# A change to a kernel

A Trainium2 kernel in Tile for eight cores. Each change is traced through the code before it is run; then its result is given, and at the end why.

## The reference

~~~python
import numpy as np
import jax
import jax.numpy as jnp
def _softmax(x, axis=-1):
    return jax.nn.softmax(x, axis=axis)
def _gelu(x):
    return jax.nn.gelu(x, approximate=True)
def _silu(x):
    return jax.nn.silu(x)
def _sigmoid(x):
    return jax.nn.sigmoid(x)
def _layernorm(x, axis=-1, eps=1e-05):
    m = jnp.mean(x, axis=axis, keepdims=True)
    v = jnp.var(x, axis=axis, keepdims=True)
    return (x - m) / jnp.sqrt(v + eps)
def _scatter_add(tgt, idx, src, axis=0):
    return tgt.at[idx].add(src)
def _segment_sum(src, seg, n):
    return jax.ops.segment_sum(src, seg, n)
kernel_name = 'mk_cond_resid_d2_seqx_r8_57bb48'
def setup_float32(seed: int=0):
    np.random.seed(seed)
    _w = jnp.asarray
    def _rec_inputs():
        import jax
        import jax.numpy as jnp
        _rk = jax.random.key(0)
        x = -0.0002071 + 1 * jax.random.normal(jax.random.fold_in(_rk, 1), (128, 32, 128), jnp.float32)
        _lenS = 32 - jax.random.randint(jax.random.fold_in(_rk, 7), (128,), 0, max(1, 32 // 4) + 1, jnp.int32)
        _lenS2 = 32 - jax.random.randint(jax.random.fold_in(_rk, 8), (128,), 0, max(1, 32 // 4) + 1, jnp.int32)
        cond_8 = jax.random.uniform(jax.random.fold_in(_rk, 11), (128, 8), jnp.float32, 0.0, 0.983423)
        return (x, cond_8)
    x, cond_8 = _rec_inputs()
    def _L0_cond_setup():
        import jax, jax.numpy as jnp
        import numpy as np
        R = 16
        ALPHA = 32.0
        SCALING = ALPHA / R
        key = jax.random.key(0)
        ks = jax.random.split(key, 6)
        B, T, C, O, E = (16, 1500, 128, 128, 8)
        x = jax.random.normal(ks[0], (B, T, C), dtype=jnp.float32)
        w = jax.random.uniform(ks[1], (B, E), dtype=jnp.float32)
        W_base = jax.random.normal(ks[2], (O, C), dtype=jnp.float32) * 0.02
        b_base = jax.random.normal(ks[3], (O,), dtype=jnp.float32) * 0.02
        As = jax.random.normal(ks[4], (E, R, C), dtype=jnp.float32) * 0.02
        Bs = jax.random.normal(ks[5], (E, O, R), dtype=jnp.float32) * 0.02
        return {'x': x, 'w': w, 'W_base': W_base, 'b_base': b_base, 'As': As, 'Bs': Bs}
    _L0_cond_all = _L0_cond_setup()
    _L0_cond_in = {k: v for k, v in _L0_cond_all.items() if k in ('W_base', 'b_base', 'As', 'Bs')}
    del _L0_cond_all
    def _L1_cond_setup():
        import jax, jax.numpy as jnp
        import numpy as np
        TOP_K = 2
        NUM_MOE_LAYERS = 12
        def _gemma_mlp(x, gate_w, up_w, down_w):
            g = jnp.einsum('bsh,hi->bsi', x, gate_w)
            u = jnp.einsum('bsh,hi->bsi', x, up_w)
            return jnp.einsum('bsi,ih->bsh', jax.nn.gelu(g, approximate=True) * u, down_w)
        key = jax.random.key(0)
        ks = jax.random.split(key, 8)
        B, S, H, I, E = (32, 32, 128, 512, 8)
        std = 0.02
        return {'x': jax.random.normal(ks[0], (B, S, H), jnp.float32), 'router_logits': jax.random.normal(ks[1], (B, E), jnp.float32), 'skill_gate': jax.random.normal(ks[2], (E, H, I), jnp.float32) * std, 'skill_up': jax.random.normal(ks[3], (E, H, I), jnp.float32) * std, 'skill_down': jax.random.normal(ks[4], (E, I, H), jnp.float32) * std, 'shared_gate': jax.random.normal(ks[5], (H, I), jnp.float32) * std, 'shared_up': jax.random.normal(ks[6], (H, I), jnp.float32) * std, 'shared_down': jax.random.normal(ks[7], (I, H), jnp.float32) * std}
    _L1_cond_all = _L1_cond_setup()
    _L1_cond_in = {k: v for k, v in _L1_cond_all.items() if k in ('skill_gate', 'skill_up', 'skill_down', 'shared_gate', 'shared_up', 'shared_down')}
    del _L1_cond_all
    return {'x': x, 'cond_8': cond_8, 'L0_cond_W_base': _L0_cond_in['W_base'], 'L0_cond_b_base': _L0_cond_in['b_base'], 'L0_cond_As': _L0_cond_in['As'], 'L0_cond_Bs': _L0_cond_in['Bs'], 'L1_cond_skill_gate': _L1_cond_in['skill_gate'], 'L1_cond_skill_up': _L1_cond_in['skill_up'], 'L1_cond_skill_down': _L1_cond_in['skill_down'], 'L1_cond_shared_gate': _L1_cond_in['shared_gate'], 'L1_cond_shared_up': _L1_cond_in['shared_up'], 'L1_cond_shared_down': _L1_cond_in['shared_down']}
def reference_float32(x, cond_8, L0_cond_W_base, L0_cond_b_base, L0_cond_As, L0_cond_Bs, L1_cond_skill_gate, L1_cond_skill_up, L1_cond_skill_down, L1_cond_shared_gate, L1_cond_shared_up, L1_cond_shared_down):
    import jax
    import jax.numpy as jnp
    def _L0_cond_ref(x, w, W_base, b_base, As, Bs):
        import jax, jax.numpy as jnp
        import numpy as np
        R = 16
        ALPHA = 32.0
        SCALING = ALPHA / R
        out = jnp.einsum('btc,oc->bto', x, W_base) + b_base
        h = jnp.einsum('btc,erc->bter', x, As)
        lora = jnp.einsum('bter,eor,be->bto', h, Bs, w)
        return out + lora * SCALING
    def _L1_cond_ref(x, router_logits, skill_gate, skill_up, skill_down, shared_gate, shared_up, shared_down):
        import jax, jax.numpy as jnp
        import numpy as np
        TOP_K = 2
        NUM_MOE_LAYERS = 12
        def _gemma_mlp(x, gate_w, up_w, down_w):
            g = jnp.einsum('bsh,hi->bsi', x, gate_w)
            u = jnp.einsum('bsh,hi->bsi', x, up_w)
            return jnp.einsum('bsi,ih->bsh', jax.nn.gelu(g, approximate=True) * u, down_w)
        B = x.shape[0]
        E = skill_gate.shape[0]
        rw = jax.nn.softmax(router_logits.astype(jnp.float32), axis=-1)
        w, sel = jax.lax.top_k(rw, TOP_K)
        w = w / w.sum(axis=-1, keepdims=True)
        w = w.astype(x.dtype)
        scale = 1.0 / NUM_MOE_LAYERS
        w = scale * w + (1.0 - scale) * jax.lax.stop_gradient(w)
        dense_w = jnp.zeros((B, E), x.dtype).at[jnp.arange(B)[:, None], sel].add(w)
        def step(acc, params):
            g, u, d, we = params
            return (acc + we[:, None, None] * _gemma_mlp(x, g, u, d), None)
        out, _ = jax.lax.scan(step, jnp.zeros_like(x), (skill_gate, skill_up, skill_down, dense_w.T))
        out = out + _gemma_mlp(x, shared_gate, shared_up, shared_down)
        return out
    x = x + _L0_cond_ref(x, cond_8, L0_cond_W_base, L0_cond_b_base, L0_cond_As, L0_cond_Bs)
    x = x + _L1_cond_ref(x, cond_8, L1_cond_skill_gate, L1_cond_skill_up, L1_cond_skill_down, L1_cond_shared_gate, L1_cond_shared_up, L1_cond_shared_down)
    return x
_drawn_inputs = setup_float32
def setup_float32(seed=0):
    import zlib
    import numpy as np
    out = dict(_drawn_inputs(seed))
    spreads = {}
    factors = {'L0_cond_b_base': 2.833,
     'L1_cond_skill_gate': 6.463,
     'L1_cond_skill_up': 6.396,
     'L1_cond_skill_down': 6.392,
     'L1_cond_shared_gate': 4.607,
     'L1_cond_shared_up': 4.525,
     'L1_cond_shared_down': 4.523}
    for name, (base, spread) in spreads.items():
        noise = np.random.default_rng([zlib.crc32(name.encode()), seed]).standard_normal(out[name].shape)
        drawn = base * np.exp(spread * noise) if base else spread * noise
        out[name] = jnp.asarray(drawn.astype(out[name].dtype))
    for name, factor in factors.items():
        out[name] = (out[name] * factor).astype(out[name].dtype)
    return out
def setup_inputs():
    return {k: jnp.asarray(v).astype(jnp.bfloat16) for k, v in setup_float32(0).items()}
def reference(**inputs):
    out = reference_float32(**{k: v.astype(jnp.float32) for k, v in inputs.items()})
    return jax.tree.map(lambda v: v.astype(jnp.bfloat16), out)
~~~

## The kernel

This version passes the check below.

~~~python
from contextlib import ExitStack
import ml_dtypes
import numpy as np
import concourse.bass as bass
import concourse.tile as tile
from concourse import mybir
from concourse.dve_ops import TENSOR_TENSOR_REDUCE
from concourse.libnrt import PhysicalAddress
from concourse.masks import make_identity
from concourse.replica_groups import get_dma_mask_from_physical, logical_to_physical_core_id
BF = mybir.dt.bfloat16
F32 = mybir.dt.float32
I32 = mybir.dt.int32
U32 = mybir.dt.uint32
U16 = mybir.dt.uint16
ACT = mybir.ActivationFunctionType
ALU = mybir.AluOpType
AX = mybir.AxisListType
ET = mybir.EngineType
R8 = ("core_b", "core_a", "hbm")
SLOT = [0, 1, 4, 5, 2, 3, 6, 7]
def input_shard_spec():
    return {"x": (R8, None, None), "cond_8": (R8, None)}
def _table():
    t = np.zeros((16, 321), np.float32)
    t[:, 177:193] = np.eye(16)
    for s in range(16):
        t[s, 0:128] = 16.0 * ((np.arange(128) % 16) == s)
        t[s, 128:144] = s < np.arange(16)
        t[s, 128 + s] = -100.0
        t[s, 144] = s
        t[s, 193:321] = (np.arange(128) // 8) == s
    t[:, 145:153] = np.arange(8)
    t[:, 153:161] = 16 * np.arange(8) + 100
    t[:, 161:177] = np.arange(16) - 100
    return t.astype(ml_dtypes.bfloat16)
def kernel(tc: tile.TileContext, ins: dict, outs: list) -> None:
    nc = tc.nc
    out = outs[0]
    x, cond = ins["x"], ins["cond_8"]
    table = nc.inline_tensor(_table(), name="route_table")
    with (
        tc.sbuf_pool(name="const", bufs=1) as cp,
        tc.sbuf_pool(name="wts", bufs=1) as wp,
        tc.sbuf_pool(name="act", bufs=1) as ap,
        tc.sbuf_pool(name="work", bufs=5) as kp,
        tc.psum_pool(name="pg", bufs=3) as pg,
        tc.psum_pool(name="pu", bufs=3) as pu,
        tc.psum_pool(name="py", bufs=2) as py,
        tc.manual_schedule(),
        ExitStack() as es,
    ):
        xtok = ap.tile([128, 4, 128], BF, name="xtok")
        nc.sync.dma_start(out=xtok[:].rearrange("p j f -> p (j f)"),
                          in_=x[:, :, :].rearrange("s t f -> (s t f)").rearrange("(p f) -> p f", p=128))
        as_ = cp.tile([128, 128], BF, name="as_")
        nc.sync.dma_start(out=as_[:], in_=ins["L0_cond_As"][:, :, :].rearrange("e r c -> (e r) c"))
        cond16 = cp.tile([16, 8], BF, name="cond16")
        nc.scalar.dma_start(out=cond16[:], in_=cond[:, :])
        bs = cp.tile([128, 8, 16], BF, name="bs")
        nc.scalar.dma_start(out=bs[:], in_=ins["L0_cond_Bs"][:, :, :].rearrange("e o r -> o e r"))
        nc.scalar.preload_act_table(ACT.Gelu_apprx_tanh)
        ct = cp.tile([16, 321], BF, name="ct")
        nc.gpsimd.dma_start(out=ct[:], in_=table[:, :])
        wb = cp.tile([128, 128], BF, name="wb")
        nc.gpsimd.dma_start(out=wb[:], in_=ins["L0_cond_W_base"][:, :])
        bb = cp.tile([128, 1], BF, name="bb")
        nc.gpsimd.dma_start(out=bb[:], in_=ins["L0_cond_b_base"][:].rearrange("(p o) -> p o", o=1))
        ident = cp.tile([128, 128], BF, name="ident")
        make_identity(nc, ident[:])
        sg = wp.tile([128, 512], BF, name="sg")
        su = wp.tile([128, 512], BF, name="su")
        sd = wp.tile([128, 4, 128], BF, name="sd")
        WG = [wp.tile([128, 2, 512], BF, name=f"wg{j}") for j in range(4)]
        WU = [wp.tile([128, 2, 512], BF, name=f"wu{j}") for j in range(4)]
        WD = [wp.tile([128, 2, 4, 128], BF, name=f"wd{j}") for j in range(4)]
        def ldg(t, n, j):
            nc.sync.dma_start(out=t[j][:], in_=ins[n][2 * j:2 * j + 2].rearrange("e h i -> h e i"))
        def ldd(j):
            (nc.gpsimd if j == 3 else nc.sync).dma_start(out=WD[j][:].rearrange("p e c h -> p e (c h)"),
                              in_=ins["L1_cond_skill_down"][2 * j:2 * j + 2].rearrange("e (p c) h -> p e (c h)", c=4))
        nc.sync.dma_start(out=sg[:], in_=ins["L1_cond_shared_gate"][:, :])
        ldg(WG, "L1_cond_skill_gate", 0)
        nc.sync.dma_start(out=su[:], in_=ins["L1_cond_shared_up"][:, :])
        ldg(WU, "L1_cond_skill_up", 0)
        ldd(0)
        for j in range(1, 4):
            ldg(WG, "L1_cond_skill_gate", j)
            ldg(WU, "L1_cond_skill_up", j)
            if j < 3:
                ldd(j)
        zz = cp.tile([128, 512], BF, name="zz")
        nc.vector.memset(zz[:], 0.0)
        oneb = cp.tile([16, 128], BF, name="oneb")
        nc.vector.memset(oneb[:], 1.0)
        ci = [cp.tile([128, 2], U16, name=f"ci{b}") for b in range(4)]
        for t in ci[2:]:
            nc.vector.memset(t[:], 0)
        xbuf = ap.tile([128, 1024 + 512 + 1024], BF, name="xbuf")
        nc.gpsimd.memset(xbuf[:, 0:1024].bitcast(F32), 0.0)
        nc.gpsimd.memset(xbuf[:, 1536:2560].bitcast(F32), 0.0)
        nc.gpsimd.dma_start(out=sd[:], in_=ins["L1_cond_shared_down"][:, :].rearrange("(p c) h -> p c h", c=4))
        x1T = xbuf[:, 1024:1536]
        ypad0 = ap.tile([128, 1056], BF, name="ypad0")
        yr = [ap.tile([128, m * 32], BF, name=f"y{b}") for b, m in enumerate((65, 34, 17, 17))]
        ypad1 = ap.tile([128, 1056], BF, name="ypad1")
        nc.vector.memset(ypad0[:].bitcast(F32), 0.0)
        nc.vector.memset(yr[0][:].bitcast(F32), 0.0)
        PIECES = [(1, 1, 0), (4, 2, 0), (2, 2, 0), (6, 2, 0), (1, 1, 1), (4, 2, 1), (2, 2, 1), (6, 2, 1)]
        got = [ap.tile([128, m, 256], BF, name=f"got{s0}{h}") for s0, m, h in PIECES]
        wm = pu.tile([128, 512], F32, name="wm", tag="u")
        def warm(n, w=512):
            for i in range(n):
                nc.tensor.matmul(wm[:, 0:w], lhsT=zz[:, 0:128], rhs=zz[:, 0:w], start=True, stop=True)
        warm(5)
        regs = {}
        for en, vs in ((nc.tensor, (1,)), (nc.scalar, (1,)), (nc.vector, (1,))):
            regs[en.engine] = {v: en.to_reg(v) for v in vs}
        cf = cp.tile([16, 8], F32, name="cf")
        nc.vector.tensor_copy(cf[:], cond16[:])
        crep = cp.tile([16, 8, 16], BF, name="crep")
        nc.vector.tensor_copy(crep[:], cond16[:].unsqueeze(2).to_broadcast([16, 8, 16]))
        m8 = cp.tile([16, 8], F32, name="m8")
        nc.vector.max(out=m8[:], in_=cf[:])
        ix = cp.tile([16, 8], U32, name="ix")
        nc.vector.max_index(out=ix[:], in_max=m8[:], in_values=cf[:])
        tps = [pg.tile([128, 2, 128], BF, name=f"tp{i}", tag="g") for i in range(2)]
        tqa = pg.tile([128, 128], BF, name="tqa", tag="g")
        pr = py.tile([128, 512], F32, name="pr", tag="y")
        main = [py.tile([128, 2, 128], F32, name="main0", tag="y")]
        l0w = [cp.tile([128, 128], BF, name=f"l0w{i}") for i in range(3)]
        xTt = [ap.tile([128, 2, 128], BF, name=f"xT{i}") for i in range(2)]
        xTh = [t[:].rearrange("p j t -> p (j t)") for t in xTt]
        for j in range(2):
            nc.tensor.transpose(tps[0][:, j, :], xtok[:, j, :], ident[:])
        nc.tensor.transpose(tqa[:], as_[:], ident[:])
        for j in range(2):
            nc.tensor.transpose(tps[1][:, j, :], xtok[:, 2 + j, :], ident[:])
        nc.tensor.matmul(pr[:, 16:32], lhsT=crep[:].rearrange("s e r -> s (e r)"), rhs=ident[0:16, 0:16], start=True, stop=True)
        def l0_x(j):
            nc.tensor.matmul(main[0][:, j, :], lhsT=xtok[:, j, :], rhs=ident[:], start=(j == 0), stop=False, skip_group_check=True)
        l0_x(0)
        nc.vector.tensor_copy(xTt[0][:], tps[0][:])
        nc.scalar.copy(l0w[0][:], tqa[:])
        nc.scalar.copy(xTt[1][:], tps[1][:])
        w2 = cp.tile([128, 16], F32, name="w2")
        nc.vector.tensor_scalar_mul(w2[:], pr[:, 16:32], 2.0)
        ixr = cp.tile([16, 2], F32, name="ixr")
        nc.vector.tensor_copy(ixr[:], ix[:, 0:2])
        ixf = cp.tile([16, 2], F32, name="ixf")
        nc.vector.tensor_tensor(out=ixf[:, 0:1], in0=ixr[:, 0:1], in1=ixr[:, 1:2], op=ALU.min)
        nc.vector.tensor_tensor(out=ixf[:, 1:2], in0=ixr[:, 0:1], in1=ixr[:, 1:2], op=ALU.max)
        tqw = pu.tile([128, 128], BF, name="tqw", tag="u")
        ph = [pu.tile([128, 512], F32, name=f"ph{i}", tag="u") for i in range(2)]
        tqb = pg.tile([128, 128], BF, name="tqb", tag="g")
        main.append(pg.tile([128, 2, 128], F32, name="main1", tag="g"))
        for i in range(2):
            nc.tensor.matmul(ph[i][:, 0:256], lhsT=l0w[0][:], rhs=xTh[i], start=True, stop=True)
            if i == 0:
                nc.tensor.transpose(tqw[:], wb[:], ident[:])
                nc.scalar.copy(l0w[1][:], tqw[:])
        l0_x(1)
        nc.tensor.transpose(tqb[:], bs[:].rearrange("o e r -> o (e r)"), ident[:])
        nc.scalar.copy(l0w[2][:], tqb[:])
        hts = [ap.tile([128, 2, 16, 8], BF, name=f"hts{i}") for i in range(2)]
        def lora(i):
            nc.vector.tensor_tensor(out=hts[i][:], in0=ph[i][:, 0:256].rearrange("p (j s t) -> p j s t", j=2, t=8),
                                    in1=w2[:].unsqueeze(1).unsqueeze(3).to_broadcast([128, 2, 16, 8]), op=ALU.mult)
        lora(0)
        lt = cp.tile([16, 2], F32, name="lt")
        mk = cp.tile([16, 2, 8], BF, name="mk")
        nc.vector.tensor_tensor(out=mk[:], in0=ct[:, 145:153].unsqueeze(1).to_broadcast([16, 2, 8]),
                                in1=ixf[:].unsqueeze(2).to_broadcast([16, 2, 8]), op=ALU.is_equal)
        lora(1)
        nc.vector.tensor_tensor(out=lt[:, 0:1], in0=ixr[:, 0:1], in1=ixr[:, 1:2], op=ALU.is_lt)
        mm = cp.tile([16, 8], BF, name="mm")
        nc.gpsimd.tensor_add(mm[:], mk[:, 0, :], mk[:, 1, :])
        d01 = cp.tile([16, 2], F32, name="d01")
        nc.gpsimd.tensor_sub(d01[:, 0:1], m8[:, 0:1], m8[:, 1:2])
        nc.gpsimd.tensor_sub(d01[:, 1:2], m8[:, 1:2], m8[:, 0:1])
        nc.gpsimd.tensor_scalar(out=lt[:, 1:2], in0=lt[:, 0:1], scalar1=2.0, scalar2=-1.0, op0=ALU.mult, op1=ALU.add)
        dd = cp.tile([16, 2], F32, name="dd")
        nc.gpsimd.tensor_scalar(out=dd[:], in0=d01[:], scalar1=lt[:, 1:2], scalar2=None, op0=ALU.mult)
        for i in range(2):
            nc.tensor.matmul(main[i][:].rearrange("p j t -> p (j t)"), lhsT=l0w[1][:], rhs=xTh[i], start=(i == 1), stop=False, skip_group_check=True)
        bbf = cp.tile([128, 1], F32, name="bbf")
        nc.scalar.copy(bbf[:], bb[:])
        x1h = x1T.rearrange("p (t h j) -> p h j t", h=2, j=2)
        def l0_end(i):
            nc.tensor.matmul(main[i][:].rearrange("p j t -> p (j t)"), lhsT=l0w[2][:], rhs=hts[i][:].rearrange("p j s t -> p (j s t)"),
                             start=False, stop=True, skip_group_check=True)
        l0_end(0)
        nc.scalar.activation(out=x1h[:, 0], in_=main[0][:], func=ACT.Identity, bias=bbf[:], scale=1.0)
        th = cp.tile([16, 2], F32, name="th")
        nc.scalar.activation(out=th[:], in_=dd[:], func=ACT.Tanh, scale=0.5)
        wk = cp.tile([16, 3], BF, name="wk")
        nc.gpsimd.tensor_scalar(out=wk[:, 0:2], in0=th[:], scalar1=0.5, scalar2=0.5, op0=ALU.mult, op1=ALU.add)
        w6 = cp.tile([16, 2], F32, name="w6")
        nc.gpsimd.tensor_tensor(out=w6[:], in0=wk[:, 0:2], in1=mk[:, :, 6], op=ALU.mult)
        nc.gpsimd.tensor_add(wk[:, 2:3], w6[:, 0:1], w6[:, 1:2])
        l0_end(1)
        nc.vector.scalar_tensor_tensor(out=x1h[:, 1], in0=main[1][:], scalar=bbf[:], in1=xTt[1][:], op0=ALU.add, op1=ALU.add)
        nc.tensor.matmul(pr[0:16, 0:8], lhsT=ct[:, 128:144], rhs=mm[:], start=True, stop=True)
        nc.tensor.matmul(pr[:, 8:16], lhsT=oneb[:], rhs=mm[:], start=True, stop=True)
        oo = cp.tile([16, 8, 16], BF, name="oo")
        nc.vector.tensor_tensor(out=oo[:], in0=pr[0:16, 0:8].unsqueeze(2).to_broadcast([16, 8, 16]),
                                in1=ct[:, 161:177].unsqueeze(1).to_broadcast([16, 8, 16]), op=ALU.is_equal)
        cnt = cp.tile([1, 8], I32, name="cnt")
        nc.vector.tensor_scalar(out=cnt[:], in0=pr[0:1, 8:16], scalar1=1.0, scalar2=32.0, op0=ALU.max, op1=ALU.mult)
        sr = cp.tile([16, 8], F32, name="sr")
        nc.vector.tensor_add(sr[:], pr[0:16, 0:8], ct[:, 153:161])
        pd = cp.tile([16, 2, 8], F32, name="pd")
        nc.gpsimd.tensor_tensor(out=pd[:], in0=mk[:], in1=sr[:].unsqueeze(1).to_broadcast([16, 2, 8]), op=ALU.mult)
        s6 = cp.tile([16, 1], BF, name="s6")
        nc.gpsimd.tensor_tensor(out=s6[:], in0=mm[:, 6:7], in1=sr[:, 6:7], op=ALU.mult)
        pi = py.tile([128, 256], F32, name="pi", tag="y")
        xl = cp.tile([16, 8], BF, name="xl")
        xi = cp.tile([128, 8], U16, name="xi")
        sl = cp.tile([128, 3], I32, name="sl")
        wt = cp.tile([128, 3], F32, name="wt")
        xs = [ap.tile([128, 2, 16, 32], BF, name=f"xs{j}") for j in range(4)]
        def xgather(j):
            nc.gpsimd.indirect_copy(xs[j][:].rearrange("p e s t -> p (e s t)").bitcast(F32).rearrange("p (n t) -> p n t", t=16),
                                    x1T.bitcast(F32).rearrange("p (s t) -> p s t", t=16), xi[:, 2 * j:2 * j + 2], i_know_this_is_slow=True)
        def lists_x():
            nc.tensor.matmul(pi[:, 0:8], lhsT=ct[:, 0:128], rhs=xl[:], start=True, stop=True)
            nc.tensor.matmul(pi[:, 64:66], lhsT=ct[:, 0:128], rhs=sid[:], start=True, stop=True)
            nc.tensor.matmul(pi[:, 66:67], lhsT=ct[:, 0:128], rhs=s6[:], start=True, stop=True)
            nc.tensor.matmul(pi[:, 32:35], lhsT=ct[:, 193:321], rhs=wk[:], start=True, stop=True)
            nc.vector.tensor_copy(xi[:], pi[:, 0:8])
            nc.vector.tensor_copy(sl[:], pi[:, 64:67])
            for j in range(4):
                xgather(j)
        def lists_clamp():
            nc.gpsimd.tensor_scalar(out=ci[0][:], in0=sl[:, 0:2], scalar1=1024, scalar2=None, op0=ALU.min)
            cm = cp.tile([128, 2], I32, name="cm")
            nc.gpsimd.tensor_scalar(out=cm[:], in0=sl[:, 0:2], scalar1=-1008, scalar2=0, op0=ALU.add, op1=ALU.max)
            nc.gpsimd.tensor_scalar(out=ci[1][:], in0=cm[:], scalar1=528, scalar2=None, op0=ALU.min)
            for b, o in ((2, -1520), (3, -1776)):
                nc.gpsimd.tensor_scalar(out=ci[b][:, 0:1], in0=sl[:, 4 - b:5 - b], scalar1=o, scalar2=0, op0=ALU.add, op1=ALU.max)
        def loads(eng_type):
            _, vals = nc.values_load_multi_w_load_instructions(
                cnt[0:1, 0:8], engines=[eng_type], min_val=1, max_val=512,
                skip_runtime_bounds_check_because="counts are clamped to 1..16 where they are computed")
            return vals
        shp = {}
        def shapes(en):
            one = (regs[en.engine][1],) * 2
            vals = loads(en.engine)
            shp[en.engine] = []
            for e in range(0, 8, 4):
                sr_ = [en.shape_register(e + i) for i in range(4)]
                en.move_shape(sr_, [[(one[0], vals[e + i]), one, one, one] for i in range(4)])
                shp[en.engine].extend(sr_)
        hs = ap.tile([128, 4, 512], BF, name="hs")
        x1v = x1T.rearrange("p (t h j) -> p h j t", h=2, j=2)
        hsv = hs[:].rearrange("p c (t h j) -> p c h j t", h=2, j=2)
        base = {}
        def base_mm(c):
            if c < 0:
                base[0] = py.tile([128, 2, 2, 128], F32, name="base", tag="y")
            for h in range(2):
                for j in range(2):
                    nc.tensor.matmul(base[0][:, h, j, :], lhsT=x1v[:, h, j] if c < 0 else hsv[:, c, h, j], rhs=ident[:] if c < 0 else sd[:, c, :],
                                     start=(c < 0 and h == 0 and j == 0), stop=(c == 3), skip_group_check=True)
        units = [("s", c) for c in range(4)] + [(e, c) for e in range(8) for c in range(4)]
        n = len(units)
        G, U, GE, HH, Y = {}, {}, {}, {}, {}
        def dyn(t, e, en):
            return t.shape_from_register(shp[en.engine][e])
        x1H, hs0 = (t.rearrange("p (t h j) -> p h t j", h=2, j=2) for t in (x1T, hs[:, 0, :]))
        def th2(t):
            return t[:, 0:256].rearrange("p (t j) -> p t j", j=2)
        def mm_gu(i, P, pool, tag, W, ws):
            if i >= n:
                return
            e, c = units[max(i, 0)]
            P[i] = pool.tile([128, 512], F32, name=tag + "_e", tag=tag)
            if i < 1:
                nc.tensor.matmul(th2(P[i]), lhsT=ws[:, bass.ds(0, 128, step=4)], rhs=x1H[:, i + 1], start=True, stop=True)
            elif e == "s":
                nc.tensor.matmul(P[i][:], lhsT=ws[:, bass.ds(c, 128, step=4)], rhs=x1T, start=True, stop=True)
            else:
                nc.tensor.matmul(dyn(P[i][:], e, nc.tensor), lhsT=W[e // 2][:, e % 2, bass.ds(c, 128, step=4)],
                                 rhs=dyn(xs[e // 2][:, e % 2].rearrange("p s t -> p (s t)"), e, nc.tensor), start=True, stop=True)
        def mm_g(i):
            mm_gu(i, G, pg, "g", WG, sg)
        def mm_u(i):
            mm_gu(i, U, pu, "u", WU, su)
        def gelu(i):
            e, c = units[max(i, 0)]
            GE[i] = kp.tile([128, 512], BF, name="ge_e", tag="ge")
            o, v = GE[i][:], G[i][:]
            if i < 1:
                o, v = o[:, 0:256], v[:, 0:256]
            elif e != "s":
                o, v = dyn(o, e, nc.scalar), dyn(v, e, nc.scalar)
            nc.scalar.activation(out=o, in_=v, func=ACT.Gelu_apprx_tanh)
        def mul(i):
            e, c = units[max(i, 0)]
            if i < 1:
                nc.vector.tensor_tensor(out=hs0[:, i + 1], in0=th2(GE[i]), in1=th2(U[i]), op=ALU.mult)
                return
            if e == "s":
                nc.vector.tensor_tensor(out=hs[:, c, :], in0=GE[i][:], in1=U[i][:], op=ALU.mult)
                return
            HH[i] = kp.tile([128, 512], BF, name="hh", tag="hh")
            nc.vector.custom_op(TENSOR_TENSOR_REDUCE, out=dyn(HH[i][:], e, nc.vector), in0=dyn(U[i][:], e, nc.vector),
                                in1=dyn(GE[i][:], e, nc.vector), s0=0.0, s1=1.0)
        def mm_d(i):
            if i < 0 or units[i][0] == "s":
                return
            e, c = units[i]
            if c == 0:
                Y[e] = py.tile([128, 512], F32, name="yps", tag="y")
            nc.tensor.matmul(dyn(Y[e][:], e, nc.tensor), lhsT=WD[e // 2][:, e % 2, c, :], rhs=dyn(HH[i][:], e, nc.tensor), start=(c == 0), stop=(c == 3))
        def yev(e):
            t, o = (yr[0], 512 * e) if e < 4 else (yr[1], 32 + 512 * (e - 4)) if e < 6 else (yr[e - 4], 32)
            nc.scalar.activation(out=dyn(t[:, o:o + 512], e, nc.scalar), in_=dyn(Y[e][:], e, nc.scalar), func=ACT.Identity)
        yg = [ap.tile([128, m, 32], BF, name=f"yg{b}") for b, m in enumerate((32, 32, 17, 17))]
        def ygather(b):
            nc.gpsimd.indirect_copy(yg[b][:].rearrange("p n t -> p (n t)").bitcast(F32).rearrange("p (n t) -> p n t", t=16),
                                    yr[b][:].bitcast(F32).rearrange("p (s t) -> p s t", t=16), ci[b][:], i_know_this_is_slow=True)
        fin = {}
        def combine(b, k, h):
            v = yg[b][:, 0:32 if b < 2 else 16].rearrange("p (k s) (q h j) -> p k h j (s q)", s=16, h=2, j=2)
            if (k, h) not in fin:
                pool, tag = (pu, "u") if k == 1 or k + h == 3 else (pg, "g")
                fin[k, h] = pool.tile([128, 2, 128], F32, name=f"fin{k}{h}", tag=tag)
            for j in range(2):
                nc.tensor.matmul(fin[k, h][:, j, :], lhsT=v[:, k if b < 2 else 0, h, j], rhs=ident[:], start=(b in (0, 2) and j == 0),
                                 stop=(b == (1, 3, 2)[k]), skip_group_check=True)
        mm_g(-1)
        mm_u(-1)
        mm_g(0)
        for e in range(8):
            nc.tensor.matmul(pi[0:16, 16 + e:17 + e], lhsT=oo[:, e, :], rhs=ct[:, 144:145], start=True, stop=True)
        mm_g(1)
        mm_u(0)
        for i in (-1, 0):
            gelu(i)
        mul(-1)
        nc.vector.tensor_copy(xl[:], pi[0:16, 16:24])
        sid = cp.tile([16, 2], BF, name="sid")
        with nc.allow_low_precision(reason="slot ids are integers below 128: exact in bf16"):
            nc.vector.tensor_reduce(out=sid[:], in_=pd[:], axis=AX.X, op=ALU.add)
        mul(0)
        mm_g(2)
        lists_x()
        mm_u(1)
        mm_u(2)
        coll = es.enter_context(tc.collective(replica_groups=[list(range(8))], shared_outs=[t[:] for t in got], sems=8))
        for t in yr[1:] + [ypad1]:
            nc.gpsimd.memset(t[:].bitcast(F32), 0.0)
        lists_clamp()
        ldd(3)
        shapes(nc.tensor)
        bsb = ap.tile([128, 512], F32, name="bsb")
        for i in range(n):
            if i == 3:
                shapes(nc.vector)
            if i == 4:
                shapes(nc.scalar)
            if i:
                gelu(i)
                mul(i)
            if i == 1:
                mm_u(3)
                base_mm(0)
            mm_g(i + 3)
            if i > 1:
                mm_u(i + 2)
            mm_d(i - 1)
            if i >= 11 and i % 4 == 3:
                yev(i // 4 - 2)
            if i == 0:
                base_mm(-1)
            if i in (2, 3, 4):
                base_mm(i - 1)
            if i == 3:
                nc.scalar.copy(wt[:], pi[:, 32:35])
            if i in (7, 9):
                nc.scalar.copy(bsb[:, 128 * (i - 7):128 * (i - 5)], base[0][:, (i - 7) // 2].rearrange("p j f -> p (j f)"))
            if i in (23, 31):
                ygather(i // 31)
            if i >= n - 3:
                combine(*((0, 0, 0), (0, 1, 0), (1, 0, 0))[i - n + 3])
        mm_d(n - 1)
        ygather(2)
        yev(7)
        ygather(3)
        osb = ap.tile([128, 2, 256], BF, name="osb")
        tmp = [ap.tile([128, 256], F32, name=f"tmp{i}") for i in range(6)]
        for b, k, h in ((1, 1, 0), (0, 0, 1), (1, 0, 1), (2, 2, 0), (2, 2, 1), (0, 1, 1), (1, 1, 1), (3, 1, 0), (3, 1, 1)):
            combine(b, k, h)
        def axpy(o, k, h, prev):
            nc.vector.scalar_tensor_tensor(out=o, in0=fin[k, h][:].rearrange("p j f -> p (j f)"), scalar=wt[:, k:k + 1], in1=prev, op0=ALU.mult, op1=ALU.add)
        axpy(tmp[0][:], 0, 0, bsb[:, 0:256])
        axpy(tmp[1][:], 2, 0, tmp[0][:])
        axpy(osb[:, 0, :], 1, 0, tmp[1][:])
        for i, k in ((2, 0), (3, 2)):
            nc.scalar.activation(out=tmp[i][:], in_=fin[k, 1][:].rearrange("p j f -> p (j f)"), func=ACT.Identity, scale=wt[:, k:k + 1])
        nc.gpsimd.tensor_add(tmp[4][:], tmp[2][:], tmp[3][:])
        axpy(tmp[5][:], 1, 1, bsb[:, 256:512])
        nc.vector.tensor_add(osb[:, 1, :], tmp[5][:], tmp[4][:])
        ov = out[:, :, :].rearrange("b t f -> (b t f)").rearrange("(r p h f) -> h p r f", r=8, p=128, h=2)
        for arm in tc.SwitchCoreId([ET.Pool, ET.SP, ET.Activation]):
            rank = arm.logical % 8
            phys = [logical_to_physical_core_id(arm.logical - rank + r, arm.node_id_4) for r in range(8)]
            masks = [get_dma_mask_from_physical(phys[r], phys[0]) for r in range(8)]
            if rank:
                to = PhysicalAddress.from_phys(phys[0])
                for h in range(2):
                    k, s0 = next((k, s0) for k, (s0, m, ph_) in enumerate(PIECES) if ph_ == h and s0 <= SLOT[rank] < s0 + m)
                    coll.remote_dma(got[k][:, SLOT[rank] - s0, :], osb[:, h, :], remote_sem=coll.sems[k], pid=to.pnc, routing_id=to.rid, dma_engine_mask=masks[rank])
            else:
                nc.gpsimd.dma_start(out=ov[0][:, 0], in_=osb[:, 0, :])
                coll.wait_entry_barrier(synchronizes=[])
                for k, (s0, m, h) in enumerate(PIECES):
                    coll.wait_inc(coll.sems[k], sum(masks[r].bit_count() for r in range(1, 8) if s0 <= SLOT[r] < s0 + m), acquire=[got[k][:]])
                    if k == 1:
                        nc.gpsimd.dma_start(out=ov[1][:, 0], in_=osb[:, 1, :])
                    (nc.gpsimd if k == 4 else nc.sync).dma_start(out=ov[h][:, s0:s0 + m], in_=got[k][:])
        es.close()
~~~

## The check

Each version is built for the chip and then run in the instruction-level simulator with its race detector on. The run must end, and the outputs must be finite and agree with the reference within bounds. A version can fail by a data race, a semaphore race, a deadlock, NaN or inf, wrong values, a read of memory that it has not written, or a refusal by the build. The simulator fills memory that was never written with NaN and refuses most reads of bytes that still belong to an earlier tile. Tile gives a tile its slot at its first write; tiles of one tag take their slots in the order in which the code first writes them, while other ready work may be reordered; a deadlock over slots is found when the kernel is built.

## Change 1, to the kernel above

~~~diff
--- before.py
+++ after.py
@@ -350,10 +350,10 @@
         mm_u(1)
         mm_u(2)
         coll = es.enter_context(tc.collective(replica_groups=[list(range(8))], shared_outs=[t[:] for t in got], sems=8))
+        ldd(3)
         for t in yr[1:] + [ypad1]:
             nc.gpsimd.memset(t[:].bitcast(F32), 0.0)
         lists_clamp()
-        ldd(3)
         shapes(nc.tensor)
         bsb = ap.tile([128, 512], F32, name="bsb")
         for i in range(n):
@@ -371,8 +371,8 @@
             if i > 1:
                 mm_u(i + 2)
             mm_d(i - 1)
-            if i >= 11 and i % 4 == 3:
-                yev(i // 4 - 2)
+            if 11 <= i < 28 and i % 4 == 3 or i in (30, 34):
+                yev((i + 2) // 4 - 3)
             if i == 0:
                 base_mm(-1)
             if i in (2, 3, 4):
@@ -381,8 +381,8 @@
                 nc.scalar.copy(wt[:], pi[:, 32:35])
             if i in (7, 9):
                 nc.scalar.copy(bsb[:, 128 * (i - 7):128 * (i - 5)], base[0][:, (i - 7) // 2].rearrange("p j f -> p (j f)"))
-            if i in (23, 31):
-                ygather(i // 31)
+            if i in (23, 30):
+                ygather(i // 30)
             if i >= n - 3:
                 combine(*((0, 0, 0), (0, 1, 0), (1, 0, 0))[i - n + 3])
         mm_d(n - 1)
~~~

### Trace

1. The hunks in order.
 - `ldd(3)` moves ahead of the memset loop and `lists_clamp()`. It is a Pool-issued DMA into `WD[3]` (pool `wts`, bufs=1).
 - The `yev` condition and index change. This touches ScalarE reads of `Y[e]` (PSUM tag "y", bufs 2) and writes of `yr[0..3]`.
 - `ygather` runs at i = 23 and 30, with index `i // 30`. This touches Pool reads of `yr[b]` and `ci[b]`, and writes of `yg[b]`.

2. `ldd(3)`: does anything it crosses touch the same bytes? The crossed instructions are memsets of `yr[1]`, `yr[2]`, `yr[3]` and `ypad1`, and the clamps from `sl` into `cm` and `ci`. None is `WD[3]`. The transfer reads only `ins["L1_cond_skill_down"][6:8]`. `WD[3]` has no earlier writer and no earlier tile in its slot. It is first read by `mm_d` for e=6, unit 28, at i=29. The four `xgather` calls in `lists_x()` and the opening of `coll` remain ahead of it, so the DMA still sits behind their Pool waits. It remains the fifth Pool DMA (`ct`, `wb`, `bb`, `sd`, `WD[3]`). The Trainium skill says the completion semaphore, not queue position, shows that data landed; Tile supplies that wait for the matmul on every schedule. This hunk closes.

3. Does the Pool order still protect the memsets? They run slightly later, yet are still traced before any `yev`. `yev(4)` at i=27 writes `yr[1]` columns 32:544 after the memset of all 1088 columns, a write after write that is tracked. Columns 0:32 and 1056:1088, the zero pads, keep the memset.

4. The new `yev` indices. `and` binds before `or`, so the condition holds for 11, 15, 19, 23, 27, 30 and 34. `(i + 2) // 4 - 3` gives 13//4-3=0, 17//4-3=1, 21//4-3=2, 25//4-3=3, 29//4-3=4, 32//4-3=5, 36//4-3=6. With n=36 the last trip is 35, and `yev(7)` follows the loop. Each expert is evacuated once.

5. Is each `Y[e]` complete by then? Expert e owns units 4+4e to 7+4e, and trip i calls `mm_d(i - 1)`. The stop matmul for e=5 is unit 27, at i=28, before i=30. For e=6 it is unit 31, at i=32, before i=34. For e=0 it is unit 7, at i=8, before i=11. No `yev` is traced ahead of its last accumulation.

6. Slots of tag "y". `Y[7]` is first written by `mm_d(32)` at i=33 and needs the slot of `Y[5]`, released by `yev(5)` at i=30, earlier than the release at i=31 would be. `Y[6]`, first written at i=29, needs `yev(4)` at i=27. Can ScalarE be stuck ahead of `yev(5)`? It stands behind `gelu(30)`, which needs `G[30]` from `mm_g(30)` at i=27 and the `ge` slot of unit 25, freed by `mul(25)`. None of these waits on `Y[7]`, so no cycle forms.

7. Bank sharing: `yev(5)` reads `Y[5]` while TensorE fills `Y[6]`, and `yev(6)` reads `Y[6]` while `Y[7]` fills. The Trainium skill warns that two engines on one bank and quadrant collide; consecutive Y tiles occupy different slots of the two, each a 2 KiB bank, so the overlap is safe.

8. Gathers. 23//30=0 and 30//30=1. `ygather(0)` comes after `yev(3)` in trip 23. In trip 30 the `yev(5)` line stands above the `ygather(1)` line, so `yr[1]` holds experts 4 and 5 (columns 32:544 and 544:1056) when gathered. An inverted order would have gathered zeros; the printed order rules that out. `ci[1]` is clamped to 528, and 528+16=544 words is exactly 1088 bf16.

9. Consumers: `combine(1, 0, 0)` at i=35 and later reads of `yg[1]` follow trip 30. `ygather(2)` after the loop reads `yr[2]`, written by `yev(6)` at i=34. TensorE at i=35 waits for Pool, which waits for `yev(5)`; that depends only on matmuls up to unit 27, plus gelu inputs issued earlier. No loop.

10. Forecast: the riskiest access is the `ygather(1)` read of `yr[1]` in trip 30, closed by `yev((i + 2) // 4 - 3)` standing above it and yielding 5 there. No fault was found, so a pass is expected.

Verdict before the run: it passes the check (chance of passing: 95 in 100).

### Result

The version passed the check.

## Why change 1 passed

A near version gave wrong values:

~~~text
AssertionError: relative error 4.185722e-01 > 2e-2
assert 0.41857223061426185 < 0.02
~~~

From that version to this one:

~~~diff
--- before.py
+++ after.py
@@ -373,5 +373,5 @@
             mm_d(i - 1)
             if 11 <= i < 28 and i % 4 == 3 or i in (30, 34):
-                yev((i + 1) // 4 - 3)
+                yev((i + 2) // 4 - 3)
             if i == 0:
                 base_mm(-1)
~~~

The risky spot is the call whose trip and expert index no longer advance together. With `yev((i + 2) // 4 - 3)`, trips 11, 15, 19, 23, 27, 30, 34 give experts 0 to 6 once each, and `yev(7)` follows the loop. In trip 30 that line stands above `ygather(i // 30)`, so `yr[1]` holds expert 5 before Pool reads it.

The near version's `(i + 1) // 4 - 3` agrees through trip 27, then gives 31 // 4 - 3 = 4 and 35 // 4 - 3 = 5. `yev(4)` runs twice, and `yev(5)` comes in trip 34, after `ygather(1)` has read expert 5's columns 544:1056 as the memset's zeros. `yev(6)` never runs, so `ygather(2)` gathers a `yr[2]` that only the memset wrote. Tokens routed to those experts lose their terms: finite, wrong, relative error 4.185722e-01. The message names no expert; the code leaves these two.

The near version also ends, as its message shows: by the printed order `Y[6]` would wait for the second `yev(4)`, and that call does not wait on the tile that takes the slot it frees. The deciding rule is Tile's: tracked reads and writes follow traced order, so a gather placed before its writer legitimately gets the older bytes.

On a chip. No chip run of this version is shown, and a pass in the simulator leaves that open.

The trace in hindsight. The forecast was right. Step 4 decided it by computing all seven indices, and step 8 placed `yev` 5 above `ygather(1)` in trip 30. The counts recheck: n = 36, expert 5's stop matmul in trip 28, expert 6's in trip 32, `Y[7]` first written in trip 33, and 528 + 16 = 544 words.

Step 8 overstates one thing: "An inverted order would have gathered zeros". Expert 5's columns 544:1056 would all be zero, but expert 4's results were written in trip 27. The column ranges that steps 3 and 8 give for `yev` are upper bounds: `dyn` limits each write to 32 columns per counted sample, and the rest keep the memset's zeros.

Steps 2, 6 and 9 doubted the moved `ldd(3)`, the "y" slots and a Pool to TensorE cycle; the pass settles these for the simulator. No step rested on left-out lines.

To carry over. When an evacuation call moves to irregular loop trips, tabulate its computed index for every trip, check that each expert occurs exactly once, and check that its trip and line precede the gather that reads its buffer, since a zeroed buffer turns a miss into silent wrong values.
